# A change to a kernel

A Trainium2 kernel in Tile for eight cores. Each change is traced through the code before it is run; then its result is given, and at the end why.

## The inputs

From the reference program:

~~~python
kernel_name = 'mk_macaron_d1_jaxref_r4_f051a0'
~~~

The reference program's inputs, by name, type and shape, before any split over the cores:

~~~text
L0_attn_x: bfloat16 [1, 2048, 512]
L0_attn_wq: bfloat16 [512, 512]
L0_attn_wk: bfloat16 [512, 128]
L0_attn_wv: bfloat16 [512, 128]
L0_attn_wo: bfloat16 [512, 512]
L0_ffn_router_w: bfloat16 [8, 512]
L0_ffn_w1: bfloat16 [8, 512, 256]
L0_ffn_w2: bfloat16 [8, 512, 256]
L0_ffn_w3: bfloat16 [8, 256, 512]
~~~

## The kernel

This version passes the check below.

~~~python
import math
import ml_dtypes
import numpy as np
from concourse import bass, mybir
F = mybir.dt.float32
B = mybir.dt.bfloat16
AF = mybir.ActivationFunctionType
AL = mybir.AluOpType
ENG = mybir.EngineType
T, D, QH, KVH, HD, G = 2048, 512, 16, 4, 32, 4
NE, DFF = 8, 256
NC_ = 8
TOK = T // NC_
P = 128
GROUPS = [list(range(8))]
EPS = 1e-5
SAFE = 60.0
def input_shard_spec():
    return {}
def _tables():
    freqs = 1.0 / 10000.0 ** (np.arange(0, HD, 2, dtype=np.float32) / HD)
    t = np.arange(T, dtype=np.float32)
    ang = t[:, None] * freqs[None, :]
    cos = np.tile(np.cos(ang), (1, 2))
    sin = np.tile(np.sin(ang), (1, 2))
    cs = np.zeros((NC_, P, 2 * TOK + 17), np.float32)
    for c in range(NC_):
        tok = 8 * np.arange(TOK) + c
        cs[c, :, :TOK] = np.tile(cos[tok].T, (4, 1))
        cs[c, :, TOK:2 * TOK] = np.tile(sin[tok].T, (4, 1))
        p = np.arange(P)
        tk = 8 * (p % 16) + p // 16
        tq = 8 * np.arange(16) + c
        cs[c, :, 2 * TOK:-1] = (tk[:, None] <= tq[None, :])
        cs[c, :, -1] = c
    rot = np.zeros((P, 2 * P + 4), np.float32)
    rot[:, :P] = np.eye(P)
    for g in range(4):
        for d in range(16):
            rot[g * 32 + d + 16, P + g * 32 + d] = -1.0
            rot[g * 32 + d, P + g * 32 + d + 16] = 1.0
        rot[g * 32:g * 32 + 32, 2 * P + g] = 1.0
    bf = ml_dtypes.bfloat16
    return cs.astype(bf), rot.astype(bf)
def kernel(tc, ins, outs):
    nc = tc.nc
    out = outs[0]
    x = ins["L0_attn_x"]
    cs_np, rot_np = _tables()
    cs_d = nc.inline_tensor(cs_np, name="rope_mask_tables")
    rot_d = nc.inline_tensor(rot_np, name="rot_ident")
    pid = nc.sync.partition_id()
    from contextlib import ExitStack
    with ExitStack() as es:
        cst = es.enter_context(tc.sbuf_pool(name="cst", bufs=1))
        wk_ = es.enter_context(tc.sbuf_pool(name="wrk", bufs=2))
        gd = es.enter_context(tc.sbuf_pool(name="gd", bufs=1))
        ps = es.enter_context(tc.psum_pool(name="ps", bufs=1))
        xr = x[0].rearrange("(j r) d -> r j d", r=NC_)
        xin = [cst.tile([P, D], B, name=f"xin{t}") for t in range(2)]
        w1 = [cst.tile([P, 4, DFF], B, name=f"w1_{e}") for e in range(NE)]
        w2 = [cst.tile([P, 4, DFF], B, name=f"w2_{e}") for e in range(NE)]
        w3 = [cst.tile([P, 2, D], B, name=f"w3_{e}") for e in range(NE)]
        src = [(w1, "L0_ffn_w1"), (w2, "L0_ffn_w2"), (w3, "L0_ffn_w3")]
        def load_w(eng, i, e):
            tl, nm = src[i]
            eng.dma_start(out=tl[e][:], in_=ins[nm][e].rearrange("(k p) f -> p k f", p=P))
        ri = cst.tile([P, 2 * P + 4], B, name="ri")
        rw = cst.tile([NE, D], B, name="rw")
        load_w(nc.scalar, 0, 0)
        nc.scalar.dma_start(out=ri[:], in_=rot_d[:, :])
        nc.scalar.dma_start(out=rw[:], in_=ins["L0_ffn_router_w"][:, :])
        for t in range(2):
            nc.sync.dma_start(out=xin[t][:], in_=xr[bass.ds(pid, 1), t * P:(t + 1) * P, :].rearrange("o p d -> (o p) d"))
        load_w(nc.sync, 1, 0)
        for e in range(1, NE + 2):
            for i in range(2 if e < NE else 0):
                load_w(nc.sync, i, e)
            if e >= 2:
                load_w(nc.sync, 2, e - 2)
        wk = cst.tile([P, 4, P], B, name="wk")
        nc.sync.dma_start(out=wk[:], in_=ins["L0_attn_wk"].rearrange("(p k) f -> p k f", p=P))
        wv = cst.tile([P, 4, P], B, name="wv")
        nc.sync.dma_start(out=wv[:], in_=ins["L0_attn_wv"].rearrange("(p k) f -> p k f", p=P))
        cs = cst.tile([P, 2 * TOK + 17], B, name="cs")
        nc.sync.dma_start(out=cs[:], in_=cs_d[bass.ds(pid, 1), :, :].rearrange("o p d -> (o p) d"))
        wq = cst.tile([P, 4, D], B, name="wq")
        nc.sync.dma_start(out=wq[:], in_=ins["L0_attn_wq"].rearrange("(p k) f -> p k f", p=P))
        wo = cst.tile([P, 4, D], B, name="wo")
        nc.sync.dma_start(out=wo[:], in_=ins["L0_attn_wo"].rearrange("(k p) f -> p k f", p=P))
        es.enter_context(tc.manual_schedule(engines={ENG.PE, ENG.Activation, ENG.DVE, ENG.Pool}))
        ident = ri[:, 0:P]
        rotm = ri[:, P:2 * P]
        gsum = ri[:, 2 * P:]
        mtile = lambda name, shape=(P, 512), dt=F: ps.tile(list(shape), dt, name=name, tag="m", bufs=2)
        nhalf = cst.tile([P, 1], F, name="nhalf")
        nc.gpsimd.memset(nhalf[:], -0.5)
        t8 = []
        for t in range(2):
            q_ = cst.tile([P, 8], F, name=f"t8_{t}")
            nc.vector.memset(q_[:], 3.0e38)
            t8.append(q_)
        warm = cst.tile([P, D], B, name="warm")
        nc.vector.memset(warm[:], 0.0)
        def keep_warm(n):
            wps = mtile("wps")
            for i in range(n):
                nc.tensor.matmul(wps[:], warm[:, 0:P], warm, start=True, stop=True)
        keep_warm(11)
        KTa = cst.tile([P, 2, 8, NC_, 16], B, name="KT")
        KT = [KTa[:, t] for t in range(2)]
        VW = KVH * (HD + 1) + KVH
        VAa = cst.tile([P, 2, 8, VW], B, name="VA")
        VA = [VAa[:, t] for t in range(2)]
        ev = [cst.tile([P, 2, NC_, 256], B, name=f"ev{t}") for t in range(2)]
        cc = es.enter_context(tc.collective(
            replica_groups=GROUPS, shared_outs=[a[:] for a in [KTa, VAa] + ev], sems=6))
        scopy, vcopy, pcopy = nc.scalar.copy, nc.vector.tensor_copy, nc.gpsimd.tensor_copy
        class Norm:
            def __init__(self, src):
                self.src = src
                self.mv = wk_.tile([P, 2], F, name="mv", tag="mv")
                self.ve = wk_.tile([P, 1], F, name="ve", tag="ve")
            def bn(self):
                self.st = wk_.tile([P, 6], F, name="st", tag="st")
                nc.vector.bn_stats(self.st[:], self.src)
                return self
            def aggr(self):
                nc.vector.bn_aggr(self.mv[:], self.st[:])
                nc.vector.tensor_scalar_add(self.ve[:], self.mv[:, 1:2], EPS)
                return self
            def stats(self):
                return self.bn().aggr()
            def rstd(self):
                self.rs = wk_.tile([P, 1], F, name="rs", tag="rs")
                nc.gpsimd.tensor_tensor(self.rs[:], self.ve[:], nhalf[:], op=AL.pow)
                return self
            def scale(self):
                self.xn = wk_.tile([P, D], B, name="xn", tag="xn")
                nc.vector.tensor_scalar(self.xn[:], self.src, self.mv[:, 0:1], self.rs[:], op0=AL.subtract, op1=AL.mult)
                return self
        def transpose_to(dst, xn, eng, eng2=None, strided=False):
            tp = mtile("tp", (P, 4, P), B)
            for k in range(4):
                nc.tensor.transpose(tp[:, k, :], xn[:, k::4] if strided else xn[:, k * P:(k + 1) * P], ident)
            if eng2:
                eng(dst[:, 0:2], tp[:, 0:2])
                eng2(dst[:, 2:4], tp[:, 2:4])
            else:
                eng(dst, tp[:])
        def router_logits(t, xnT):
            lg = mtile("lg", (P, NE))
            for k in range(4):
                nc.tensor.matmul(lg[:], xnT[:, k, :], rwT[:, k, :], start=(k == 0), stop=(k == 3))
            l = wk_.tile([P, NE], F, name="l", tag="l")
            nc.vector.tensor_copy(l[:], lg[:])
            return l
        def router_weights(t, l):
            m8 = wk_.tile([P, 8], F, name="m8", tag="m8")
            nc.vector.max(m8[:], l[:])
            mid = wk_.tile([P, 1], F, name="mid", tag="mid")
            nc.vector.tensor_scalar(mid[:], m8[:, 0:1], m8[:, 1:2], -0.5, op0=AL.add, op1=AL.mult)
            th = wk_.tile([P, NE], F, name="th", tag="th")
            nc.scalar.activation(th[:], l[:], AF.Tanh, bias=mid[:], scale=1.0)
            nc.vector.tensor_copy(t8[t][:, 0:2], m8[:, 0:2])
            r = wk_.tile([P, NE], F, name="r", tag="r")
            nc.vector.match_replace(r[:], t8[t][:], l[:], -3.0e38)
            sel = wk_.tile([P, NE], F, name="sel", tag="sel")
            nc.vector.tensor_tensor(sel[:], r[:], l[:], op=AL.not_equal)
            c0 = wk_.tile([P, NE], F, name="c0", tag="c0")
            nc.vector.scalar_tensor_tensor(c0[:], th[:], 1.0, sel[:], op0=AL.add, op1=AL.mult)
            c = wk_.tile([P, NE], B, name="c", tag="c")
            nc.vector.tensor_scalar(c[:], c0[:], 0.25, None, op0=AL.mult)
            return c
        def router_bcast(c, cb, eng, eng2=None):
            for h in range(2):
                cp = mtile("cp", (P, 4, P))
                for e in range(4):
                    nc.tensor.matmul(cp[:, e, :], c[:, 4 * h + e:4 * h + e + 1].to_broadcast([P, P]), ident, start=True, stop=True)
                (eng2 if h and eng2 else eng)(cb[:, 4 * h:4 * h + 4, :], cp[:])
        done = {}
        begun = set()
        class Expert:
            def __init__(self, e, xnT, cb, tag):
                n = self.n = P
                self.e, self.xnT, self.cb = e, xnT, cb
                if len(tag) == 2:
                    self.gv = [ps.tile([P, 2, n], F, name="gv", tag=k, bufs=2)[:] for k in tag]
                else:
                    gv = ps.tile([P, 2, 2, n], F, name="gv", tag=tag, bufs=2)
                    self.gv = [gv[:, i] for i in range(2)]
            def mms(self, i, w):
                for f in range(2):
                    for k in range(4):
                        nc.tensor.matmul(self.gv[i][:, f, :], w[:, k, f * P:(f + 1) * P], self.xnT[:, k, :], start=(k == 0), stop=(k == 3))
            def mm(self, i):
                self.mms(i, (w1, w2)[i][self.e])
                return self
            def project(self):
                return self.mm(0).mm(1).silu()
            def silu(self):
                return self.tanh().gate()
            def tanh(self):
                self.th = wk_.tile([P, 2, self.n], F, name="fth", tag="fth", bufs=3)
                nc.scalar.activation(self.th[:], self.gv[0], AF.Tanh, scale=0.5)
                return self
            def gate(self):
                self.u = wk_.tile([P, 2, self.n], B, name="fu", tag="fu", bufs=4)
                nc.vector.scalar_tensor_tensor(self.u[:], self.th[:], 1.0, self.gv[0], op0=AL.add, op1=AL.mult)
                return self
            def combine(self):
                return self.route(nc.vector).times_v()
            def route(self, eng):
                n = self.n
                self.uc = wk_.tile([P, 2, n], B, name="fuc", tag="fuc", bufs=3)
                eng.tensor_mul(self.uc[:], self.u[:], self.cb.unsqueeze(1).to_broadcast([P, 2, n]))
                return self
            def times_v(self):
                n = self.n
                self.h = wk_.tile([P, 2, n], B, name="fh", tag="fh", bufs=12)
                nc.vector.scalar_tensor_tensor(self.h[:], self.uc[:], 0.5, self.gv[1], op0=AL.mult, op1=AL.mult)
                return self
            def all(self):
                return self.project().combine()
            def down(self, accs):
                e, i = self.e, done.setdefault(id(accs), [0, accs])
                n = D // len(accs)
                for q, a in enumerate(accs):
                    self.down_part(a, slice(q * n, q * n + n), i[0], id(accs) in begun)
                i[0] += 1
            def down_part(self, a, c, i, begun=False):
                for f in range(2):
                    nc.tensor.matmul(a, self.h[:, f, :], w3[self.e][:, f, c], start=(i == 0 and f == 0 and not begun), stop=(i == NE - 1 and f == 1))
        def ptile(name, tag, bufs=2):
            return ps.tile([P, D], F, name=name, tag=tag, bufs=bufs)
        xnTj = [cst.tile([P, 4, P], B, name=f"xnTj{t}") for t in range(2)]
        cbj = [cst.tile([P, NE, P], B, name=f"cbj{t}") for t in range(2)]
        def ffn1(e, t, tag="s"):
            return Expert(e, xnTj[t][:], cbj[t][:, e, :], tag)
        n0, n1 = [Norm(xin[t][:]) for t in range(2)]
        n0.stats().rstd()
        n1.bn()
        n0.scale()
        n1.aggr().rstd()
        rwT = cst.tile([P, 4, NE], B, name="rwT")
        rps = mtile("rps", (P, 4, NE), B)
        for k in range(4):
            nc.tensor.transpose(rps[:, k, :], rw[:, k * P:(k + 1) * P], ri[0:NE, 0:NE])
        nc.scalar.copy(rwT[:], rps[:])
        transpose_to(xnTj[0][:], n0.xn, vcopy)
        n1.scale()
        l0 = router_logits(0, xnTj[0][:])
        c0 = router_weights(0, l0)
        queue = [ffn1(0, 0).mm(0)]
        transpose_to(xnTj[1][:], n1.xn, scopy)
        queue[0].mm(1).silu()
        queue.append(ffn1(1, 0).project())
        router_bcast(c0, cbj[0][:], vcopy, scopy)
        queue.append(ffn1(2, 0, "o").mm(0).mm(1))
        pd = []
        for kb in range(8):
            t_ = cst.tile([P, 4, 4, P], B, name=f"pd{kb}")
            if kb:
                nc.gpsimd.memset(t_[:, :, :, 0:16 * kb], 0.0)
            pd.append(t_)
        vb = [cst.tile([P, VW], B, name=f"vb{t}") for t in range(2)]
        vbh = [vb[t][:, 0:KVH * (HD + 1)].rearrange("p (g d) -> p g d", g=4) for t in range(2)]
        for t in range(2):
            nc.gpsimd.memset(vb[t][:], 1.0)
        one4 = cst.tile([4, P], B, name="one4")
        nc.gpsimd.memset(one4[:], 1.0)
        qza = cst.tile([P, 2, 4, 4, P], B, name="qz")
        qz = [qza[:, t] for t in range(2)]
        for t in range(2):
            nc.gpsimd.memset(qz[t], 0.0)
        x1 = [cst.tile([P, D], F, name=f"x1_{t}") for t in range(2)]
        xnT2 = [cst.tile([P, 4, P], B, name=f"xnT2_{t}") for t in range(2)]
        for ex in queue[:2]:
            ex.combine()
        queue[2].silu().combine()
        queue.append(ffn1(3, 0, "m").all())
        c1 = router_weights(1, router_logits(1, xnTj[1][:]))
        b0 = ffn1(0, 1, "o").project()
        acc1 = [[ptile(f"acc1{t}", "o")[:]] for t in range(2)]
        begun.add(id(acc1[0]))
        queue.append(ffn1(4, 0).all())
        nc.tensor.matmul(acc1[0][0], ident, xin[0][:], start=True, stop=False)
        queue.pop(0).down(acc1[0])
        queue.append(ffn1(5, 0).all())
        queue.pop(0).down(acc1[0])
        router_bcast(c1, cbj[1][:], scopy)
        queue.pop(0).down(acc1[0])
        bq = [b0.combine()]
        queue.pop(0).down(acc1[0])
        for e in range(6, NE):
            queue.append(ffn1(e, 0).all())
            queue.pop(0).down(acc1[0])
        bq.append(ffn1(1, 1).all())
        def ffn1_b(e, tag="s"):
            bq.append(ffn1(e, 1, tag).all())
            bq.pop(0).down(acc1[1])
        while queue:
            queue.pop(0).down(acc1[0])
        nA = Norm(acc1[0][0]).stats().rstd().scale()
        wkr = cst.tile([P, 4, KVH, 2, HD // 2], B, name="wkr")
        wkv = wk[:].rearrange("p k (g i d) -> p k g i d", g=4, i=2)
        for k in range(4):
            nc.gpsimd.tensor_scalar_mul(wkr[:, k, :, 0, :], wkv[:, k, :, 1, :], -1.0)
            nc.gpsimd.tensor_copy(wkr[:, k, :, 1, :], wkv[:, k, :, 0, :])
        ffn1_b(2)
        ffn1_b(3, "m")
        wqp = cst.tile([P, 4, 4, KVH, HD], B, name="wqp")
        for k in range(4):
            (scopy if k < 2 else nc.gpsimd.tensor_copy)(wqp[:, k, :, :, :], wq[:, k, :].rearrange("p (g h d) -> p h g d", g=4, h=4))
        kT = [cst.tile([P, P], B, name=f"kT{t}") for t in range(2)]
        qT = [cst.tile([P, 4, P], B, name=f"qT{t}") for t in range(2)]
        def cos_sin(t):
            return cs[:, t * P:(t + 1) * P], cs[:, TOK + t * P:TOK + (t + 1) * P]
        def kv(t):
            X = xnT2[t]
            cosb, sinb = cos_sin(t)
            pk = ps.tile([P, 3, P], F, name="pk", tag="m", bufs=2)
            for i in range(3):
                for k in range(4):
                    if i == 2:
                        nc.tensor.matmul(pk[:, 2, :], X[:, k, :], wv[:, k, :], start=(k == 0), stop=(k == 3))
                    else:
                        w = wk[:, k, :] if i == 0 else wkr[:, k].rearrange("p g i d -> p (g i d)")
                        nc.tensor.matmul(pk[:, i, :], w, X[:, k, :], start=(k == 0), stop=(k == 3))
            ka = wk_.tile([P, P], F, name="ka", tag="ka")
            kb_ = wk_.tile([P, P], F, name="kb", tag="kb")
            nc.vector.tensor_mul(ka[:], pk[:, 0, :], cosb)
            nc.vector.tensor_mul(kb_[:], pk[:, 1, :], sinb)
            nc.scalar.copy(vbh[t][:, :, 0:HD], pk[:, 2, :].rearrange("p (g d) -> p g d", g=4))
            nc.vector.tensor_add(kT[t][:], ka[:], kb_[:])
            box["n"] = cc.remote_dma_broadcast_einops(KT[t], kT[t][:], remote_sem=cc.sems[t], repeat="R p (k j) -> S p k R j", sizes={"k": 8})
            nc.vector.tensor_mul(k2[t][:], kT[t][:], kT[t][:])
        k2 = [cst.tile([P, P], B, name=f"k2_{t}") for t in range(2)]
        box = {}
        def v_send(t, eng):
            nps = mtile("nps", (P, 4))
            nc.tensor.matmul(nps[:], k2[t][:], gsum, start=True, stop=True)
            eng(vb[t][:, KVH * (HD + 1):], nps[:])
            n = box["n"] + cc.remote_dma_broadcast_einops(VA[t], vb[t][:], remote_sem=cc.sems[t], repeat="R (k j) f -> S (R j) k f", sizes={"k": 8})
            cc.wait_inc(cc.sems[t], n, acquire=[KT[t], VA[t]])
        def q_proj_part(t, pq, hs):
            for h in hs:
                for k in range(4):
                    nc.tensor.matmul(pq[:, h, :], wqp[:, k, h].rearrange("p g d -> p (g d)"), xnT2[t][:, k, :], start=(k == 0), stop=(k == 3))
        def q_copy(pq, eng):
            qb = wk_.tile([P, 4, P], B, name="qb", tag="qb", bufs=1)
            eng(qb[:], pq[:])
            return qb
        def q_proj(t, eng):
            pq = ps.tile([P, 4, P], F, name="pq", tag="m", bufs=2)
            q_proj_part(t, pq, range(4))
            return q_copy(pq, eng)
        def q_cos(t, qb, eng):
            a = wk_.tile([P, 4, P], B, name="ra", tag="ra", bufs=1)
            eng.tensor_mul(a[:], qb[:], cos_sin(t)[0].unsqueeze(1).to_broadcast([P, 4, P]))
            return a
        def q_rope(t, qb, a):
            sinb = cos_sin(t)[1]
            pr = ps.tile([P, 4, P], F, name="pr", tag="m", bufs=2)
            nc.tensor.matmul(pr[:], rotm, qb[:], start=True, stop=True)
            b_ = wk_.tile([P, 4, P], B, name="rb", tag="rb", bufs=1)
            nc.vector.tensor_mul(b_[:], pr[:], sinb.unsqueeze(1).to_broadcast([P, 4, P]))
            nc.vector.tensor_add(qT[t][:], a[:], b_[:])
        def q_spread(t, engs):
            for g in range(4):
                rows = slice(32 * g, 32 * g + 32)
                engs[g](qz[t][rows, g], qT[t][rows])
        qm = cst.tile([4, 2], F, name="qm")
        dg4 = cst.tile([4, 2, 4], B, name="dg4")
        qg = cst.tile([P, 2, KVH], F, name="qg")
        sb = cst.tile([P, 24], F, name="sb")
        fx = cst.tile([P, 24], F, name="fx")
        mx = cst.tile([P, 2], B, name="mx")
        safe = cst.tile([1, 2], mybir.dt.int32, name="safe")
        q2 = xnTj
        def q_squares(t, qb, eng):
            eng.tensor_mul(q2[t][:], qb[:], qb[:])
        def q_max(t):
            nq = mtile("nq", (4, D))
            nc.tensor.matmul(nq[:], gsum, q2[t][:], start=True, stop=True)
            nc.vector.tensor_reduce(qm[:, t:t + 1], nq[:], axis=mybir.AxisListType.X, op=AL.max)
            nc.vector.tensor_scalar(dg4[:, t], ident[0:4, 0:4], qm[:, t:t + 1], None, op0=AL.mult)
        def q_bcast(t):
            qp = mtile("qp", (P, 4))
            nc.tensor.matmul(qp[:], one4[:], dg4[:, t], start=True, stop=True)
            nc.vector.tensor_copy(qg[:, t], qp[:])
        def key_bounds(c, k, t):
            pr = wk_.tile([P, 8, KVH], F, name="kpr", tag="kpr")
            nc.vector.tensor_mul(pr[:], VA[k][:, :, KVH * (HD + 1):], qg[:, t].unsqueeze(1).to_broadcast([P, 8, KVH]))
            nc.vector.tensor_reduce(sb[:, c], pr[:], axis=mybir.AxisListType.X, op=AL.max)
            nc.vector.tensor_scalar(fx[:, c], sb[:, c], SAFE * SAFE * HD, 1.0 / math.sqrt(HD), op0=AL.is_le, op1=AL.mult)
        def bound_max(t):
            nc.vector.tensor_reduce(mx[:, t:t + 1], sb[:, 8 * t:8 + 16 * t], axis=mybir.AxisListType.X, op=AL.max)
        def bound(t):
            mp = mtile("mp", (1, P), B)
            nc.tensor.transpose(mp[:], mx[:, t:t + 1], ident)
            m2 = wk_.tile([1, 1], F, name="m2", tag="m2")
            nc.vector.tensor_reduce(m2[:], mp[:], axis=mybir.AxisListType.X, op=AL.max)
            nc.vector.tensor_scalar(safe[:, t:t + 1], m2[:], SAFE * SAFE * HD, None, op0=AL.is_le)
        def guard(t):
            ok = nc.values_load(safe[0:1, t:t + 1], min_val=0, max_val=1)
            with tc.If(ok < 1):
                guarded(t)
        def guarded(t):
            f1 = lambda name, n=1: gd.tile([P, n], F, name=name)
            ws = wk_.tile([P, 1024], F, name="gw", tag="pt", bufs=4)
            io, ss, thr = ws[:, 0:512], ws[:, 512:1024], f1("thr", 4)
            m, m1, rd, oa = f1("gm"), f1("gm1"), f1("grd"), f1("goa", HD + 1)
            neg, pp, pT = [pd[i][:].rearrange("p g h n -> p (g h n)")[:, 0:512] for i in (1, 2, 3)]
            nc.gpsimd.iota(io, pattern=[[128, 4], [1, 8], [8, 16]], base=0, channel_multiplier=-8, allow_small_or_imprecise_dtypes=True)
            nc.gpsimd.iota(thr[:], pattern=[[-512, 4]], base=8 * P * t, channel_multiplier=0, allow_small_or_imprecise_dtypes=True)
            cf = f1("cf")
            nc.gpsimd.tensor_copy(cf[:], cs[:, 2 * TOK + 16:2 * TOK + 17])
            nc.vector.tensor_scalar(thr[:], thr[:], cf[:], None, op0=AL.add)
            ktf = KTa[:].rearrange("p t k r j -> p (t k r j)")
            vaf = VAa[:].rearrange("p t k f -> p (t k f)")
            qzf = qz[t].rearrange("p g h n -> p (g h n)")
            with tc.For_i(0, QH) as i:
                def scores(ch):
                    sp = mtile("gs")
                    nc.tensor.matmul(sp[:], qzf[:, bass.ds(i * P, P)], ktf[:, bass.ds(ch * 512, 512)], start=True, stop=True)
                    nc.vector.tensor_scalar(neg, io, thr[:, bass.ds(ch, 1)], -1e30, op0=AL.is_gt, op1=AL.mult)
                    nc.vector.scalar_tensor_tensor(ss, sp[:], 1.0 / math.sqrt(HD), neg, op0=AL.mult, op1=AL.add)
                nc.vector.memset(m[:], -3e38)
                nc.vector.memset(oa[:], 0.0)
                with tc.For_i(0, 2 + 2 * t) as ch:
                    scores(ch)
                    nc.vector.tensor_reduce(m1[:], ss, axis=mybir.AxisListType.X, op=AL.max)
                    nc.vector.tensor_tensor(m[:], m[:], m1[:], op=AL.max)
                nc.vector.tensor_scalar_mul(m[:], m[:], -1.0)
                with tc.For_i(0, 2 + 2 * t) as ch:
                    scores(ch)
                    nc.scalar.activation(pp, ss, AF.Exp, bias=m[:], scale=1.0)
                    tp = mtile("gt", (P, 4, P), B)
                    for k in range(4):
                        nc.tensor.transpose(tp[:, k, :], pp[:, k * P:k * P + P], ident)
                    nc.vector.tensor_copy(pT.rearrange("p (k n) -> p k n", k=4), tp[:])
                    op = mtile("go", (P, HD + 1))
                    for k in range(4):
                        nc.tensor.matmul(op[:], pT[:, k * P:k * P + P], vaf[:, bass.ds(ch * (4 * VW) + k * VW + (i // G) * (HD + 1), HD + 1)], start=(k == 0), stop=(k == 3))
                    nc.vector.tensor_add(oa[:], oa[:], op[:])
                nc.vector.reciprocal(rd[:], oa[:, HD:HD + 1])
                nc.vector.tensor_scalar(osb[t][:, bass.ds(i * HD, HD)], oa[:, 0:HD], rd[:], None, op0=AL.mult)
            if t == 0:
                for p_ in pd[1:4]:
                    nc.vector.memset(p_[:], 0.0)
        b4 = ffn1(4, 1).mm(0)
        transpose_to(xnT2[0][:], nA.xn, scopy, strided=True)
        b4.mm(1).tanh()
        bq.pop(0).down(acc1[1])
        kv(0)
        qb = q_proj(0, scopy)
        nc.scalar.copy(x1[0][:], acc1[0][0])
        v_send(0, vcopy)
        qa = q_cos(0, qb, nc.gpsimd)
        nc.scalar.activation(q2[0][:], qb[:], AF.Square)
        bq.append(b4.gate().combine())
        b5 = ffn1(5, 1).mm(0).mm(1).tanh()
        q_rope(0, qb, qa)
        q_max(0)
        q_spread(0, [vcopy, scopy, pcopy, pcopy])
        bq.pop(0).down(acc1[1])
        b6 = ffn1(6, 1, "o").mm(0).mm(1).tanh()
        q_bcast(0)
        key_bounds(slice(0, 8), 0, 0)
        bound_max(0)
        bq.pop(0).down(acc1[1])
        bq.append(b5.gate().combine())
        bq.append(b6.gate().combine())
        mask = cs[:, 2 * TOK:2 * TOK + 16]
        osb = [cst.tile([P, D], B, name=f"osb{t}") for t in range(2)]
        x2 = [cst.tile([P, D], F, name=f"x2_{t}") for t in range(2)]
        xnT3 = [cst.tile([P, 4, P], B, name=f"xnT3_{t}") for t in range(2)]
        cb2 = [cst.tile([P, NE, P], B, name=f"cb2_{t}") for t in range(2)]
        class Attention:
            def __init__(self, t, order, extra):
                self.t, self.extra = t, extra
                self.pieces = [(kb, gs) for kb in order for gs in ([range(4)] if kb - 8 * t >= 4 else [range(2), range(2, 4)])]
                self.first, self.last = order[0], order[-1]
                self.left = len(self.pieces)
                self.pts = {}
                self.o = None
            def scores(self, kb, gs):
                t = self.t
                diag = kb >= 8 * t
                if kb not in self.pts:
                    self.pts[kb] = pd[kb - 8 * t] if diag else wk_.tile([P, 4, 4, P], B, name="pt", tag="pt", bufs=4)
                pt = self.pts[kb]
                lo = max(0, 16 * (kb - 8 * t))
                n = P - lo
                kt = KT[kb // 8][:, kb % 8, :, :].rearrange("p r j -> p (r j)")
                sp = ps.tile([P, len(gs), 1024 // len(gs)], F, name="sc", tag="s", bufs=2)
                s = sp[:, :, 0:4 * n].rearrange("p g (h j) -> p g h j", h=4)
                for i, g in enumerate(gs):
                    if diag:
                        nc.tensor.matmul(s[:, i], kt, qz[t][:, g, :, lo:P], start=True, stop=True)
                    else:
                        rows = slice(32 * g, 32 * g + 32)
                        nc.tensor.matmul(s[:, i], kt[rows], qT[t][rows, :, lo:P], start=True, stop=True, tile_position=(32 * g, 0))
                g0, g1 = gs[0], gs[-1] + 1
                nc.scalar.activation(pt[:, g0:g1, :, lo:P], s, AF.Exp, scale=fx[:, 8 * t + kb:8 * t + kb + 1])
                if diag:
                    dg = pt[:, g0:g1, :, lo:lo + 16].rearrange("p g h j -> p (g h) j")
                    nc.gpsimd.tensor_mul(dg, dg, mask.unsqueeze(1).to_broadcast([P, 4 * len(gs), 16]))
            def pv(self, kb, gs):
                if self.o is None:
                    self.ob = [ps.tile([P, D], F, name=f"o{i}", tag="o", bufs=2) for i in range(2)]
                    self.o = [a[:, 0:8 * (HD + 1)].rearrange("p (h d) -> p h d", h=8) for a in self.ob]
                pt = self.pts[kb]
                for g in gs:
                    gp = g // 2
                    start = kb == self.first and g % 2 == 0
                    for h in range(4):
                        nc.tensor.matmul(self.o[gp][:, 4 * (g % 2) + h, :], pt[:, g, h, :], VA[kb // 8][:, kb % 8, g * (HD + 1):(g + 1) * (HD + 1)],
                                         start=(start and h == 0), stop=(kb == self.last), skip_group_check=True)
                self.left -= 1
                if self.left == 0:
                    for i in range(2):
                        rd = wk_.tile([P, 8, 1], F, name="rd", tag="rd")
                        nc.vector.reciprocal(rd[:], self.o[i][:, :, HD:HD + 1])
                        nc.vector.tensor_mul(osb[self.t][:, 256 * i:256 * i + 256].rearrange("p (h d) -> p h d", h=8), self.o[i][:, :, 0:HD], rd[:].to_broadcast([P, 8, HD]))
            def warm(self, gp, n):
                for _ in range(n):
                    nc.tensor.matmul(self.ob[gp][:, 8 * (HD + 1):D], warm[:, 0:P], warm[:, 8 * (HD + 1):D],
                                     start=False, stop=False, skip_group_check=True)
        def attention(parts):
            wait = []
            for at in parts:
                for n, (kb, gs) in enumerate(at.pieces):
                    at.scores(kb, gs)
                    wait.append((at, kb, gs))
                    last = None
                    while len(wait) > 3 or (at is not wait[0][0] and len(wait) > 1):
                        last = wait.pop(0)
                        last[0].pv(*last[1:])
                    k = at.extra(n)
                    if k and last and last[0].left:
                        last[0].warm(last[2][-1] // 2, k)
            for at, kb, gs in wait:
                at.pv(kb, gs)
        def out_proj(t, eng, eng2=None):
            oT = wk_.tile([P, 4, P], B, name="oT", tag="oT")
            transpose_to(oT[:], osb[t], eng, eng2)
            return oT
        def out_proj2(t, oT, ks):
            if 0 in ks:
                box["po"] = mtile("po")
            for k in ks:
                nc.tensor.matmul(box["po"][:], oT[:, k, :], wo[:, k, :], start=(k == 0), stop=(k == 3))
        def out_proj3(t):
            nc.vector.tensor_add(x2[t][:], box["po"][:], x1[t][:])
            return Norm(x2[t][:])
        def extra_a(n):
            if n == 0:
                box["b7"] = ffn1(7, 1, "m").mm(0).mm(1).tanh()
            elif n == 1:
                bq.append(box["b7"].gate().combine())
                bq.pop(0).down(acc1[1])
            elif n == 2:
                bq.pop(0).down(acc1[1])
                bq.pop(0).down(acc1[1])
                nc.vector.tensor_add(x1[1][:], acc1[1][0], xin[1][:])
                box["n"] = Norm(x1[1][:]).stats().rstd()
            elif n == 3:
                box["n"].scale()
            elif n == 5:
                bound(0)
            elif n == 6:
                transpose_to(xnT2[1][:], box["n"].xn, vcopy, strided=True)
            elif n == 7:
                kv(1)
                box["pq"] = ps.tile([P, 4, P], F, name="pq", tag="m", bufs=2)
                q_proj_part(1, box["pq"], (0, 1))
            elif n == 8:
                q_proj_part(1, box["pq"], (2, 3))
                box["qb"] = q_copy(box["pq"], scopy)
                nc.scalar.activation(q2[1][:], box["qb"][:], AF.Square)
                box["qa"] = q_cos(1, box["qb"], nc.vector)
            elif n == 9:
                v_send(1, vcopy)
                q_rope(1, box["qb"], box["qa"])
            elif n == 10:
                q_max(1)
            elif n == 11:
                q_bcast(1)
                key_bounds(slice(8, 16), 0, 1)
                q_spread(1, [vcopy] * 4)
            return 0
        x1h = [cst.tile([P, D], B, name=f"x1h{q}") for q in range(2)]
        ha = []
        def ffn2_a(e, tag="m"):
            return Expert(e, xnT3[0][:], cb2[0][:, e, :], tag)
        def extra_b(n):
            if n == 0:
                guard(0)
            elif n == 1:
                key_bounds(slice(16, 24), 1, 1)
                bound_max(1)
            elif n == 2:
                box["oT"] = out_proj(0, vcopy)
            elif n == 3:
                out_proj2(0, box["oT"], range(4))
                box["n"] = out_proj3(0).stats().rstd()
            elif n == 4:
                bound(1)
                box["n"].scale()
                return 1
            elif n == 7:
                transpose_to(xnT3[0][:], box["n"].xn, vcopy)
            elif n == 8:
                box["l"] = router_logits(0, xnT3[0][:])
                box["c"] = router_weights(0, box["l"])
            elif n == 11:
                router_bcast(box["c"], cb2[0][:], vcopy)
            if 12 <= n < 28:
                if n % 2 == 0:
                    ha.append(ffn2_a(n // 2 - 6).mm(0))
                else:
                    ha[-1].mm(1).silu().combine()
            if n == 16:
                nc.vector.tensor_copy(x1h[0][:], x1[1][:])
                nc.vector.tensor_sub(x1h[1][:], x1[1][:], x1h[0][:])
            return 0
        at_b = Attention(1, [0, 8, 15, 9, 14, 10, 13, 11, 12] + list(range(1, 8)), extra_b)
        attention([Attention(0, [7, 0, 1, 2, 3, 4, 5, 6], extra_a), at_b])
        yb = [cst.tile([P, D], B, name=f"yb{t}") for t in range(2)]
        ov = out[0].rearrange("(t p r) d -> t p r d", t=2, r=NC_)
        def finish(t, acc, h, sem):
            c = slice(256 * h, 256 * h + 256)
            nc.vector.tensor_add(yb[t][:, c], acc, x2[t][:, c])
            n = cc.remote_dma_broadcast_einops(ev[t][:, h], yb[t][:, c], remote_sem=cc.sems[sem], repeat="R p f -> S p R f")
            cc.wait_inc(cc.sems[sem], n, acquire=[ev[t][:, h]])
            nc.sync.dma_start(out=ov[t][:, :, c], in_=ev[t][:, h])
        accA = [ptile("accA", "s")[:]]
        po = ptile("po", "s")
        for q in range(2):
            nc.tensor.matmul(po[:], ident, x1h[q][:], start=(q == 0), stop=False)
        for e in range(2):
            ha[e].down(accA)
        guard(1)
        oT = wk_.tile([P, 4, P], B, name="oT", tag="oT")
        transpose_to(oT[:], osb[1], vcopy)
        ha[2].down(accA)
        for k in range(4):
            nc.tensor.matmul(po[:], oT[:, k, :], wo[:, k, :], start=False, stop=(k == 3))
        nB = Norm(po[:]).stats().rstd().scale()
        nc.scalar.copy(x2[1][:], po[:])
        for e in range(3, NE - 1):
            ha[e].down(accA)
        transpose_to(xnT3[1][:], nB.xn, vcopy)
        ha[NE - 1].down(accA)
        def ffn2_b(e):
            return Expert(e, xnT3[1][:], cb2[1][:, e, :], {2: "s", 3: "m", 6: "sm", 7: "mo"}.get(e, "o"))
        cB = router_weights(1, router_logits(1, xnT3[1][:]))
        hb = []
        for h in range(2):
            hb.append(ffn2_b(h).project())
            finish(0, accA[0][:, 256 * h:256 * h + 256], h, 2 + h)
        accB = ps.tile([P, 128], F, name="accB0", tag="s", bufs=2)
        router_bcast(cB, cb2[1][:], scopy)
        hb.append(ffn2_b(2).mm(0).mm(1).tanh())
        for h in range(2):
            hb[h].combine()
        hb[2].gate().combine()
        hb.append(ffn2_b(3).all())
        quarter = lambda q: slice(128 * q, 128 * q + 128)
        hb[0].down_part(accB[:], quarter(0), 0)
        for e in range(4, NE - 2):
            hb.append(ffn2_b(e).project().route(nc.gpsimd))
            if e > 4:
                hb[e - 1].times_v()
            hb[e - 3].down_part(accB[:], quarter(0), e - 3)
        hb.append(ffn2_b(NE - 2).mm(0).tanh())
        hb.append(ffn2_b(NE - 1).mm(0).tanh())
        hb[NE - 2].gate().route(nc.gpsimd).mm(1)
        hb[NE - 3].times_v()
        hb[NE - 5].down_part(accB[:], quarter(0), NE - 5)
        hb[NE - 1].gate().route(nc.vector).mm(1)
        hb[NE - 2].times_v()
        hb[NE - 1].times_v()
        hb[NE - 4].down_part(accB[:], quarter(0), NE - 4)
        acc1q = ps.tile([P, 128], F, name="accB1", tag="m", bufs=2)
        hb[NE - 3].down_part(accB[:], quarter(0), NE - 3)
        for e in range(NE - 3):
            hb[e].down_part(acc1q[:], quarter(1), e)
        for q in range(4):
            if q:
                accB = acc1q if q == 1 else ps.tile([P, 128], F, name=f"accB{q}", tag="smos"[q], bufs=2)
            for e in range((NE - 2, NE - 3, 0, 0)[q], NE):
                hb[e].down_part(accB[:], quarter(q), e)
            nc.vector.tensor_add(yb[1][:, quarter(q)], accB[:], x2[1][:, quarter(q)])
            n = cc.remote_dma_broadcast_einops(ev[1][:, q // 2, :, quarter(q % 2)], yb[1][:, quarter(q)], remote_sem=cc.sems[4 + q // 2], repeat="R p f -> S p R f")
        for h in range(2):
            cc.wait_inc(cc.sems[4 + h], 2 * n, acquire=[ev[1][:, h]])
            nc.sync.dma_start(out=ov[1][:, :, 256 * h:256 * h + 256], in_=ev[1][:, h])
~~~

## The check

Each version is built for the chip and then run in the instruction-level simulator with its race detector on. The run must end, and the outputs must be finite and agree with the reference within bounds. A version can fail by a data race, a semaphore race, a deadlock, NaN or inf, wrong values, a read of memory that it has not written, or a refusal by the build. The simulator fills memory that was never written with NaN and refuses most reads of bytes that still belong to an earlier tile. Tile gives a tile its slot at its first write; tiles of one tag take their slots in the order in which the code first writes them, while other ready work may be reordered; a deadlock over slots is found when the kernel is built.

## Change 1, to the kernel above

~~~diff
--- before.py
+++ after.py
@@ -621,7 +621,9 @@
                 if n % 2 == 0:
                     ha.append(ffn2_a(n // 2 - 6).mm(0))
                 else:
-                    ha[-1].mm(1).silu().combine()
+                    ha[-1].mm(1).tanh()
+                    if n < 27:
+                        ha[-1].gate().combine()
             if n == 16:
                 nc.vector.tensor_copy(x1h[0][:], x1[1][:])
                 nc.vector.tensor_sub(x1h[1][:], x1[1][:], x1h[0][:])
@@ -645,6 +647,7 @@
         guard(1)
         oT = wk_.tile([P, 4, P], B, name="oT", tag="oT")
         transpose_to(oT[:], osb[1], vcopy)
+        ha[NE - 1].gate().combine()
         ha[2].down(accA)
         for k in range(4):
             nc.tensor.matmul(po[:], oT[:, k, :], wo[:, k, :], start=False, stop=(k == 3))
~~~

### Trace

1. The diff, hunk by hunk.
- Hunk 1, `extra_b`: at odd n the expert does `mm(1).tanh()`, and `gate().combine()` only for `n < 27`. It touches the expert's `gv` (tag "m", 2 slots), `fth` (3), `fu` (4), `fuc` (3) and `fh` (12).
- Hunk 2, after `transpose_to(oT[:], osb[1], vcopy)`: `ha[NE - 1].gate().combine()` is added. It touches the same tiles for expert 7, all on DVE. No semaphore, shape or index of a collective changes.

2. Which trips are affected? `Attention(1, ...)` covers 16 key blocks. Blocks 12 to 15 give one piece each and the other twelve give two, so there are 28 pieces, n = 0..27. At n=12, `ffn2_a(0).mm(0)` runs; at n=13, `mm(1).tanh()` then gate and combine. At n=20 and 21 expert 4 does the same. At n=26 comes `ffn2_a(7).mm(0)`, and n=27 stops after `tanh()`. Only `ha[7]` is deferred, and hunk 2's index `NE - 1` is 7. Gate and combine therefore run exactly once per expert.

3. Are the deferred values written before they are read? `self.th` is written by the Activation at n=27. `gate` reads `self.th` and `self.gv[0]`, writes `self.u`; `route` reads `self.u` and `cb`; `times_v` reads `self.uc` and `self.gv[1]` and writes `self.h`. Both halves of `gv` come from `mm(0)` and `mm(1)`, at n=26 and 27. The first reader of `ha[7].h` is `ha[NE - 1].down(accA)`, after the loop over 3..6 and after the second transpose. The write still comes first in the code, so Tile draws the dependency. This closes.

4. Does anything overwrite `th` or `cb2[0]` in between? The next `fth` is written in `ffn2_b(0).project()`, after hunk 2, and that tag has three slots. `cb2[0]` is written only at n=11. `guarded(1)` takes `ws` from tag "pt" and scratch from `pd[1..3]`; neither is `th`. For `fh`, eight `ha` results are live at most beside FFN1 results already consumed, under the 12 slots. `fu` and `fuc` see the same order of first writes as before. Nothing collides.

5. Tag "m" is the tight one. `gv` is `[P, 2, 2, 128]` fp32, 2048 bytes per partition, one whole bank. `ha[6].gv` is last read at n=25. `ha[7].gv` takes a slot at n=26 and now keeps it past `guard(1)` and past the `tp` of `transpose_to(oT...)`. Does `tp` still find a slot? The other slot has no live holder: attention uses "s" and "o", and `accA` and `po` use "s". `tp` takes it and is freed by `vcopy`.

6. What about `guarded(1)`, whose `gs`, `gs`, `gt`, `go` are all tag "m"? They are built even if the branch is not taken, now with one free slot.
- First inner loop: `gs` is written by one matmul and last read by `scalar_tensor_tensor`, then freed.
- Second inner loop: `gs` is read into `ss` before `pp` is computed; `gt` is written by transposes that need `pp`; `go` is written by matmuls that need `pT`, the copy out of `gt`.

Each tile's last read precedes the next tile's first write, by the order of the loops or by data, so a single slot serves all four in turn. A strictly alternating choice of slots would ask the second `gs` to wait on `ha[7].gv`, which is released only after the `If`. Slots are, however, allocated from a free pool, so the freed slot is the one taken. No cycle follows.

7. Is there a cycle across engine queues under `manual_schedule`? PE runs the `oT` transposes, then `ha[2].down`, then the `po` matmuls. DVE runs the `tp` copy, then gate, route and `times_v` of expert 7, then the stats of `po`. The DVE additions need only the earlier matmuls and tanh. The next "m" tile after `tp` is the `tp` of `transpose_to(xnT3[1]...)`; its slot is free after the `oT` copy or after `times_v`, both earlier. No engine waits on a later instruction of its own.

8. Are the operands legal, and can banks collide? `gate` reads `th` from SBUF and `gv[0]` from PSUM; `times_v` reads `uc` from SBUF and `gv[1]` from PSUM. The Trainium skill allows VectorE at most one tensor input from PSUM, and each has one. `route` is wholly in SBUF. `gv` keeps a bank of its own while live, so the PE writes to `tp`, `accA` and `po` fall in other banks. `gv`'s groups ended with `stop` before the reads, so no later `first_mm` in that bank clears a group still open.

9. Weighing: the same arithmetic runs once, later, and before its only consumer. The riskiest new access is the late read of `ha[7].gv` across `guard(1)`; it closes on the serial chain through `ss`, `pp` and `pT`, which lets `guarded` run on one "m" slot. What remains is a slot deadlock at build if slots alternate rather than come from a pool. The forecast is a pass.

Verdict before the run: it passes the check (chance of passing: 80 in 100).

### Result

The version deadlocked.

~~~text
concourse.bass_interp.DeadlockException: Deadlock detected!
Tile gs_2023 (needed by I-1985, BassTileConditionalBlock from kernel.py::407) is waiting for a slot of tag 'm' of pool 'ps' (bufs=2); only 1 of that tag's slots is held (by gv_1900), but this control-flow block can't start until as many are free as its body uses.
If the tiles on a line above must be live at the same time, raise bufs= for their tag or give some of them another tag.
Core 0, ins I-2063, InstMatmult from kernel.py::145 deadlocked waiting for instruction I-2060, InstTensorScalarPtr from kernel.py::448 to complete in instruction I-2063
Core 0, ins I-2063, InstMatmult from kernel.py::145 deadlocked waiting for instruction I-2054, InstMatmult from kernel.py::445 to start in instruction I-2063
Core 0, ins I-2063, InstMatmult from kernel.py::145 deadlocked waiting for instruction I-1985, BassTileConditionalBlock from kernel.py::407 to start in instruction I-2063
Core 0, ins I-2063, InstMatmult from kernel.py::145 deadlocked waiting for instruction I-2024, InstMatmult from kernel.py::426 to start in instruction I-2063
Core 0, ins I-2064, InstMatmult from kernel.py::145 deadlocked waiting for instruction I-2060, InstTensorScalarPtr from kernel.py::448 to complete in instruction I-2064
Core 0, ins I-2064, InstMatmult from kernel.py::145 deadlocked waiting for instruction I-2054, InstMatmult from kernel.py::445 to start in instruction I-2064
Core 0, ins I-2064, InstMatmult from kernel.py::145 deadlocked waiting for instruction I-2024, InstMatmult from kernel.py::426 to start in instruction I-2064
Core 0, ins I-2064, InstMatmult from kernel.py::145 deadlocked waiting for instruction I-2063, InstMatmult from kernel.py::145 to start in instruction I-2064
Core 0, ins I-2065, InstMatmult from kernel.py::145 deadlocked waiting for instruc
~~~

## Trying a fix

The message says that I-1985, the `tc.If` of `guard(1)`, needs both slots of tag "m" free, while `gv_1900` holds one. The body uses that tag for `gs`, `gt` and `go`, so step 6's serial reuse of one slot does not satisfy the block. `gv_1900` is `ha[7].gv`: filled at n=26 and 27, its last read is `times_v`, which the added `ha[NE - 1].gate().combine()` puts after the block on DVE. The block waits for that read, and the read stands behind the block. I-2063, an `oT` transpose, waits behind both I-1985 and its `osb` write I-2060; the list is cut at I-2065. With the body's `gs`, `gt` and `go` on tag "m", the last read must precede `guard(1)`. While `ha[7].gv` is filled and held, tags "s" and "o" are taken by scores, `accA`, `po` and attention outputs, so moving the added line serves better than retagging that tile.

~~~diff
--- before.py
+++ after.py
@@ -645,8 +645,8 @@
         for e in range(2):
             ha[e].down(accA)
+        ha[NE - 1].gate().combine()
         guard(1)
         oT = wk_.tile([P, 4, P], B, name="oT", tag="oT")
         transpose_to(oT[:], osb[1], vcopy)
-        ha[NE - 1].gate().combine()
         ha[2].down(accA)
         for k in range(4):
~~~

`times_v` of expert 7 now precedes `guard(1)` in DVE order and needs only the matmuls and tanh of n=26 and 27, so both "m" slots come free before the block. Gate and combine still follow the final attention divisions, as the change intended. The order of first writes of `fu`, `fuc` and `fh` stays that of the passing kernel, and `ha[7].h` is written well before its `down`. The remaining risk is an unnoticed queue dependency, which weighs little. Chance of passing: 95 in 100.

The patched version passed the check.

The run confirms that the patched version passes the check; it was not run on a chip. The patch cures the fault. It gives up the placement of expert 7's gate and combine behind `guard(1)` and the `oT` copy, but keeps them after the attention loop. The forecast's "needs only the matmuls and tanh of n=26 and 27" is false: `route` also reads `self.cb`, from `cb2[0]`, written at n=11.

## Why change 1 failed

An `If` block is scheduled as one unit and starts only when as many slots of a tag are free as its whole body uses; the message states this rule. Serial reuse inside the body does not lower that count. Before the change, `combine()` at n=27 placed the last read of expert 7's `gv` ahead of `guard(1)`, so no "m" slot depended on work behind the block.

On a chip. The build stops while the instructions are being ordered, so no program exists and nothing reaches a chip.

The trace in hindsight. Step 6 went wrong. It found the right place, "now with one free slot", then closed with "a single slot serves all four in turn". That assumed that the `If` block can start with one slot free and have its tiles take that slot in turn during the body. The printed code showed the conflict: `with tc.If(ok < 1):` around a body on tag "m" with `bufs=2`, and a holder released only below it. The message prints no number for the slots that the body claims, but with one of two held the block could not start, so it claims both. Before the run, four tile requests on a two-slot tag made both the safe count.

Step 7 left the block out of the cycle. Its close, "No engine waits on a later instruction of its own", is false: the block holds DVE work, such as the write of `osb[1]`, and waited for a later DVE instruction. Step 5's free slot for `tp` is beside the point, since `tp` comes after the block. Step 9 repeated step 6's close; it named a slot deadlock but tied it to alternating slots, which is not the mechanism reported. Step 7's "The DVE additions need only the earlier matmuls and tanh" also leaves out `cb2[0]`, written at n=11; that omission has no part in the deadlock. In the patched version the late read comes before the block, so `ha[7].gv` no longer has to keep its slot across it.

To carry over. When a change moves a pool tile's last reader past a `tc.If` whose body uses the tile's tag, count that tag's slots still held at the block's start against what the whole body uses, rather than tracing reuse inside the body.
